# A change to a kernel

A Trainium2 kernel in raw Bass. Each change is traced through the code before it is run; then its result is given, and at the end why.

## The inputs

From the reference program:

~~~python
kernel_name = 'mk_seq_preln_d1_jaxref_r4_bfeaa9'
_drawn_inputs = setup_inputs
def setup_inputs(seed: int=0):
    np.random.seed(seed)
    _w = jnp.asarray
    def _L0_attn_setup():
        import jax, jax.numpy as jnp
        import numpy as np
        from jax import lax
        DIM = 256
        B, N = (4, 1024)
        def _rmsnorm(x, gamma):
            scale = jnp.asarray(x.shape[-1], x.dtype) ** 0.5
            norm = jnp.sqrt(jnp.sum(x * x, axis=-1, keepdims=True))
            return x / jnp.maximum(norm, 1e-12) * scale * gamma
        key = jax.random.key(seed)
        k1, k2 = jax.random.split(key)
        x = jax.random.normal(k1, (B, N, DIM), dtype=jnp.float32)
        w_qkva = jax.random.normal(k2, (3 * DIM, DIM), dtype=jnp.float32) * DIM ** (-0.5)
        gamma = jnp.ones((DIM,), dtype=jnp.float32)
        return {'x': x, 'w_qkva': w_qkva, 'gamma': gamma}
    _L0_attn_in = _L0_attn_setup()
    def _L0_ffn_setup():
        import jax, jax.numpy as jnp
        import numpy as np
        D_MODEL = 256
        HIDDEN = 1024
        NUM_ROUTED = 7
        TOP_K = 2
        def _swiglu(x_flat, wg, wu, wd):
            g = jnp.einsum('nd,edh->enh', x_flat, wg)
            u = jnp.einsum('nd,edh->enh', x_flat, wu)
            h = jax.nn.silu(g) * u
            return jnp.einsum('enh,ehd->end', h, wd)
        key = jax.random.key(seed)
        ks = jax.random.split(key, 8)
        s = 0.02
        return {'x': jax.random.normal(ks[0], (4, 512, D_MODEL), jnp.float32), 'router_w': jax.random.normal(ks[1], (NUM_ROUTED, D_MODEL), jnp.float32) * s, 'w_gate': jax.random.normal(ks[2], (NUM_ROUTED, D_MODEL, HIDDEN), jnp.float32) * s, 'w_up': jax.random.normal(ks[3], (NUM_ROUTED, D_MODEL, HIDDEN), jnp.float32) * s, 'w_down': jax.random.normal(ks[4], (NUM_ROUTED, HIDDEN, D_MODEL), jnp.float32) * s, 'sw_gate': jax.random.normal(ks[5], (1, D_MODEL, HIDDEN), jnp.float32) * s, 'sw_up': jax.random.normal(ks[6], (1, D_MODEL, HIDDEN), jnp.float32) * s, 'sw_down': jax.random.normal(ks[7], (1, HIDDEN, D_MODEL), jnp.float32) * s}
    _L0_ffn_in = _L0_ffn_setup()
    _d = {'L0_attn_x': _L0_attn_in['x'], 'L0_attn_w_qkva': _L0_attn_in['w_qkva'], 'L0_attn_gamma': _L0_attn_in['gamma'], 'L0_ffn_router_w': _L0_ffn_in['router_w'], 'L0_ffn_w_gate': _L0_ffn_in['w_gate'], 'L0_ffn_w_up': _L0_ffn_in['w_up'], 'L0_ffn_w_down': _L0_ffn_in['w_down'], 'L0_ffn_sw_gate': _L0_ffn_in['sw_gate'], 'L0_ffn_sw_up': _L0_ffn_in['sw_up'], 'L0_ffn_sw_down': _L0_ffn_in['sw_down']}
    _x0 = _d['L0_attn_x']
    _d['L0_attn_x'] = jax.random.normal(jax.random.fold_in(jax.random.key(seed), 1), (4, 1024, 256), dtype=_x0.dtype)
    del _x0
    return _d
def setup_inputs(seed=0):
    import zlib
    import numpy as np
    out = dict(_drawn_inputs(seed))
    spreads = {'L0_attn_gamma': (1.0, 0.2)}
    factors = {'L0_ffn_router_w': 4.691,
     'L0_ffn_w_gate': 3.991,
     'L0_ffn_w_up': 3.944,
     'L0_ffn_w_down': 3.948,
     'L0_ffn_sw_gate': 2.85,
     'L0_ffn_sw_up': 2.817,
     'L0_ffn_sw_down': 2.818}
    for name, (base, spread) in spreads.items():
        noise = np.random.default_rng([zlib.crc32(name.encode()), seed]).standard_normal(out[name].shape)
        drawn = base * np.exp(spread * noise) if base else spread * noise
        out[name] = jnp.asarray(drawn.astype(out[name].dtype))
    for name, factor in factors.items():
        out[name] = (out[name] * factor).astype(out[name].dtype)
    return out
~~~

## The kernel

This version passes the check below. Parts that the changes do not touch are left out, as marked.

~~~python
from contextlib import ExitStack
import concourse.bass as bass
from concourse import mybir
F32 = mybir.dt.float32
F32R = mybir.dt.float32r
F16 = mybir.dt.float16
I32 = mybir.dt.int32
ALU = mybir.AluOpType
ACT = mybir.ActivationFunctionType
AX_X = mybir.AxisListType.X
P = 128
SLOT = 256
# ... lines 13 to 16 left out
def preln_scan_moe_kernel(nc, x, w_qkva, gamma, router_w, w_gate, w_up, w_down,
                          sw_gate, sw_up, sw_down, out):
    B, S, D = x.shape
# ... lines 20 to 24 left out
    NC = N // CH
# ... lines 26 to 74 left out
    with ExitStack() as ctx:
# ... lines 76 to 196 left out
        ps = ctx.enter_context(nc.psum_tensor("ps", [P, 8, 512], F32))
# ... lines 198 to 239 left out
        lg_psum = sem("lg_psum")
        lg_ready = sem("lg_ready")
# ... lines 242 to 260 left out
        gated = sem("gated")
# ... lines 262 to 297 left out
        def raw_rows(gate, up, down):
            return (gate.rearrange("(p k) h -> p k h", p=P), up.rearrange("(p k) h -> p k h", p=P),
                    down.rearrange("(j p) d -> p j d", p=P))
# ... lines 301 to 608 left out
        def _(act):
# ... lines 610 to 695 left out
            def lone(i, between=()):
                n = slot_of(i)
                for p in range(PAIRS):
# ... lines 699 to 701 left out
                    act.wait_ge(gated, q + 1)
# ... lines 703 to 711 left out
            def slot(n, h, r=None, nxt=None, turns=(), early=False, between=()):
                for p in range(PAIRS):
# ... lines 714 to 720 left out
                    act.wait_ge(gated, q + 3)
# ... lines 722 to 737 left out
            def quad(n, h, r=None, nxt=None, turns=((2, 2), (5, 3)), early=False, between=()):
                for j in range(JH):
# ... lines 740 to 746 left out
                    act.wait_ge(gated, q + 3)
# ... lines 748 to 801 left out
        def _(pe):
# ... lines 803 to 826 left out
            def turn_h(g):
                pe.wait_ge(h_ready1, g)
                pe.wait_ge(hT_split, g)
                if g >= 4:
                    pe.wait_ge(lg_ready, g - 3)
# ... lines 832 to 845 left out
            def route(g, bank):
                pe.wait_ge(zT_ready, g + 1)
                if g >= 1:
                    pe.wait_ge(lg_ready, g)
# ... lines 850 to 912 left out
            def last_back():
                turn_back(NC - 1, 4)
            def last_routes(g):
                pe.wait_ge(res_ready, NC - 1)
                route(g, 7)
# ... lines 918 to 931 left out
            def slot(n, h, buf, m=None, between=(), down=None, skip=NS):
# ... lines 933 to 937 left out
                for p in range(PAIRS):
                    q = n * PAIRS + p
                    pe.wait_ge(gated, q + 1)
# ... lines 941 to 956 left out
                if down is None:
# ... lines 958 to 960 left out
                for p in range(PAIRS):
# ... lines 962 to 964 left out
                    if p == 0 and down is not None:
                        down()
                last.then_inc(down_psum, 1)
            def down_wide(j, both, hi, tiles=range(ST)):
                for t in tiles:
                    pe.matmul(ps[:, 4 + t, :].rearrange("p (b d) -> p b d", d=D),
                              h_hi[:, j, t * P:(t + 1) * P], both[:, :, 2, j * D:(j + 1) * D],
                              start=j == 0, stop=False)
                    last = pe.matmul(ps[:, 4 + t, 0:D], h_lo[:, j, t * P:(t + 1) * P],
                                     hi[:, 2, j * D:(j + 1) * D], start=False, stop=j == JH - 1)
                return last
            def quad(n, h, buf, m=None, between=(), skip=NS, ahead=2, wide=True, apart=False):
                pe.wait_ge(x_split, n - skip + 2)
                if m is not None:
                    for k in range(2):
                        pe.wait_ge(wlo_ready[k], m + 1)
                both, hi, lo = w_both[buf], w_hi[buf], w_lo[buf]
                for j in range(JH):
                    pe.wait_ge(gated, n * PAIRS + (j + 1))
                    if j in between:
                        between[j]()
                    for part in range(2):
                        terms = [(w, xx, kd) for kd in range(KD)
                                 for w, xx in ((hi, xs_hi), (hi, xs_lo), (lo, xs_hi))]
                        for i, (w, xx, kd) in enumerate(terms):
                            last = pe.matmul(ps[:, 2 * (j % 2) + part, :],
                                             w[:, part, kd * H + j * P:kd * H + (j + 1) * P],
                                             xx[:, h // 2, kd, :], start=i == 0, stop=i == len(terms) - 1)
                    last.then_inc(gu_psum, 1)
                if m is not None:
                    pe.wait_ge(wlo_ready[2], m + 1)
                pe.wait_ge(down_free, n + 1)
                for j in range(JH):
                    pe.wait_ge(h_ready, (n - skip) * PAIRS + (j + 3))
                    last = down_wide(j, both, hi)
                last.then_inc(down_psum, 1)
                if JH in between:
                    between[JH]()
                if ahead:
                    pe.wait_ge(x_split, n - skip + 4)
                for t in range(ST, 2 * ST):
                    for j in range(JH):
                        if wide:
                            last = down_wide(j, both, hi, (t,))
                            continue
                        terms = ((h_hi, hi), (h_hi, lo), (h_lo, hi))
                        for i, (a, w) in enumerate(terms):
                            o = ps[:, t + 4, 0:D] if apart else ps[:, 6, (t - ST) * D:(t - ST + 1) * D]
                            last = pe.matmul(o, a[:, j, t * P:(t + 1) * P],
                                             w[:, 2, j * D:(j + 1) * D], start=j == 0 and i == 0,
                                             stop=j == JH - 1 and i == len(terms) - 1)
                    if apart:
                        last.then_inc(last_psum, 1)
                    if t == ST and JH + 1 in between:
                        between[JH + 1]()
                if not apart:
                    last.then_inc(down_psum, 1)
            def lone(i):
                n = slot_of(i)
                x = unit(xs_lone, n % 4)
                w = w_lone[i]
                pe.wait_ge(xT_psum, n + 3)
                pe.wait_ge(lone_in[i], 32)
                for p in range(PAIRS):
                    q = n * PAIRS + p
                    pe.wait_ge(gated, q + 1)
                    for j in (2 * p, 2 * p + 1):
                        for part in range(2):
                            o = ps[:, 2 * (p % 2) + j % 2, part * SLOT:part * SLOT + P]
                            for kd in range(KD):
                                at = kd * H + j * P
                                last = pe.matmul(o, w[:, part, at:at + P], x[:, kd, 0:P],
                                                 start=kd == 0, stop=kd == KD - 1)
                    last.then_inc(gu_psum, 1)
                pe.wait_ge(lone_down_in[i], 16)
                pe.wait_ge(down_free, n + 1)
                for p in range(PAIRS):
                    pe.wait_ge(gated, n * PAIRS + p + 3)
                    for j in (2 * p, 2 * p + 1):
                        last = pe.matmul(ps[:, 4, 0:D], h_lone[:, j, 0:P], w[:, 2, j * D:(j + 1) * D],
                                         start=j == 0, stop=j == JH - 1)
# ... lines 1046 to 1053 stand in the diff
                quad(n, n % 4, 0, skip=0, ahead=2 if n + 2 < SA else 0, wide=False,
                     between={j: lambda cs=cs: [list_part(c) for c in cs] for j, cs in at.items()})
            for i in range(NS):
                lone(i)
            with pe.Fori(0, QUADS // 2) as i:
                for u in range(2):
                    quad(i * 4 + (R0 + 2 * u), 2 - 2 * u, u, m=i * 2 + (1 + u))
            P0 = R0 + 2 * QUADS
            with pe.Fori(0, PAIRED // 4) as i:
                for u in range(4):
                    slot(i * 4 + (P0 + u), (P0 + u) % 4, u % 2, m=i * 4 + (QUADS + 1 + u))
            quad(NB0, NB0 % 4, 0, m=TURNS + 1, wide=False)
            quad(NB0 + 2, (NB0 + 2) % 4, 0, ahead=0, wide=False, apart=True)
        @block.vector
        def _(dve):
            for s, n in ((xT_psum, 2), (gated, 2), (h_ready, 2), (down_psum, 1), (down_free, 1),
                         (y_free, 2)):
                dve.sem_inc(s, n)
            made = [0]
            def step(ins):
                made[0] += 1
                ins.then_inc(dve_step, 1)
                dve.wait_ge(dve_step, made[0])
            dve.memset(logits[:, :, E:EP], LOWEST)
            dve.memset(keep[:, :, 1:TILES], 1.0)
            step(dve.memset(keep[:, :, 0:1], 0.0))
            def collect(g, stats, signal):
                if g >= 1:
                    dve.wait_ge(signal, g)
                for k in range(CT):
                    if signal is mv1_taken and g == 0 and k % 2 == 0:
                        dve.wait_ge(x_half[k // 2], 16)
                    last = dve.bn_stats(stats[:, k, :], resid[:, g * CT + k, :])
                step(last)
            def settle(g, stats, mv, signal):
                for k in range(CT):
                    last = dve.bn_aggr(mv[:, g * CT + k, :], stats[:, k, :])
                last.then_inc(signal, 1)
                dve.wait_ge(signal, g + 1)
            def statistics(g, stats, mv, signal):
                collect(g, stats, signal)
                settle(g, stats, mv, signal)
            def collect1(g):
                if g >= 1:
                    dve.wait_ge(x_in[g], 16)
                collect(g, stats1, mv1_taken)
            def settle1(g):
                ts = slice(g * CT, (g + 1) * CT)
                if g < 2:
                    settle(g, stats1, mv1, mv1_taken)
                    dve.tensor_scalar(var1[:, ts], mv1[:, ts, 1], FLOOR, None, ALU.max).then_inc(mv1_ready, 1)
                    return
                for k in range(CT):
                    last = dve.bn_aggr(mv1[:, g * CT + k, :], stats1[:, k, :])
                last.then_inc(mv1_taken, 1)
            def statistics1(g):
                collect1(g)
                settle1(g)
            def first_rows():
                dve.wait_ge(scaled1, 1)
                for t in range(CT):
                    dve.tensor_scalar(z_all[:, t, :], resid[:, t, :], mv1[:, t, 0:1], scale1[:, t:t + 1],
                                      ALU.subtract, ALU.mult).then_inc(h_first, 1)
            def first_lo(kd, rounded, signal):
                dve.wait_ge(rounded, 1)
                dve.tensor_tensor(hT_lo[:, 0, kd, :], ps[:, 4 + kd, :], hT_hi[:, 0, kd, :].bitcast(F32),
                                  ALU.subtract).then_inc(signal, 1)
            def h_lo_part(g):
                bank = 0 if g else 4
                dve.wait_ge(hT_half, g)
                dve.tensor_tensor(hT_lo[:, g % 2, 0, :], ps[:, bank, :], hT_hi[:, g % 2, 0, :].bitcast(F32),
                                  ALU.subtract).then_inc(hT_lo_half, 1)
                dve.wait_ge(hT_rounded, g + 1)
                dve.tensor_tensor(hT_lo[:, g % 2, 1, :], ps[:, bank + 1, :], hT_hi[:, g % 2, 1, :].bitcast(F32),
                                  ALU.subtract).then_inc(hT_split, 1)
            def residual(g, bank=6, stats=True):
                dve.wait_ge(o_psum, g + 1)
                rows = resid[:, g * CT:(g + 1) * CT, :]
                back = ps[:, bank:bank + 2, :].rearrange("p b (k d) -> p (b k) d", d=D)
                dve.tensor_tensor(rows, back, rows, ALU.add).then_inc(res_ready, 1)
                if stats:
                    statistics2(g)
            def statistics2(g):
                dve.wait_ge(res_ready, g + 1)
                statistics(g, stats2, mv2, mv2_ready)
# ... lines 1139 to 1146 left out
            def take_logits(g, bank):
                dve.wait_ge(lg_psum, g + 1)
                dve.tensor_copy(logits[:, g * CT:(g + 1) * CT, 0:E],
                                ps[:, bank, 0:CT * EP].rearrange("p (k e) -> p k e", e=EP)[:, :, 0:E]
                                ).then_inc(lg_ready, 1)
# ... lines 1152 to 1214 left out
            for g in range(NC):
                if g >= 1:
                    residual(g - 1)
                if g >= 3:
                    take_logits(g - 3, 0)
# ... lines 1220 to 1236 left out
            def choose(k):
                if k == 0:
                    dve.wait_ge(lg_ready, NC)
# ... lines 1240 to 1280 left out
            def places():
# ... lines 1282 to 1288 left out
            def pair_targets():
# ... lines 1290 to 1295 left out
            def lone_places():
# ... lines 1297 to 1300 left out
            def lone_targets():
# ... lines 1302 to 1317 left out
            def find_pairs():
                step(dve.tensor_tensor(paired, tmp[:, :, :], each(pair_at), ALU.is_ge))
                step(dve.tensor_tensor(alone, tmp[:, :, :], each(lone_at), ALU.is_ge))
# ... lines 1321 to 1474 left out
            def gate(n, at, par, early, skip, up):
# ... lines 1476 to 1479 left out
                dve.tensor_tensor(h32_of(par, early), up, silu[:, par, :, :], ALU.mult).then_inc(gated, 1)
# ... lines 1481 to 1491 left out
            def slot(n, h, turns=(), nxt=None, routed=None, shared=None, early=False, between=(), skip=NS):
                for p in range(PAIRS):
                    par = p % 2
                    gate(n, p, par, early, skip, ps[:, 2 * par:2 * par + 2, SLOT:2 * SLOT])
                    if ("gated", p) in between:
                        between["gated", p]()
# ... lines 1498 to 1506 left out
                if "down" in between:
                    between["down"]()
# ... lines 1509 to 1512 left out
                if routed is not None:
                    dve.wait_ge(y_half, routed)
                    dve.tensor_tensor(y_rows[:, h % 2, :, :], ps[:, 4:6, 0:D], y_rows[:, h % 2, :, :], ALU.add
                                      ).then_inc(down_free, 1)
            def quad(n, h, turns=(), kind="pair", nxt=None, routed=None, shared=None, early=False, between=(), skip=NS,
                     apart=False):
                for j in range(JH):
                    par = j % 2
                    gate(n, j, par, early, skip, ps[:, 2 * par + 1, :].rearrange("p (j n) -> p j n", j=2))
                    if ("gated", j) in between:
                        between["gated", j]()
                    rest(n, j, par, early, skip, h_lo[:, j, :].rearrange("p (j n) -> p j n", j=2),
                         h_hi[:, j, :].rearrange("p (j n) -> p j n", j=2))
                    if j in between:
                        between[j]()
                    for at, ahead, nth in turns:
                        if j == at + 1 and kind == "pair":
                            x_lo(n + ahead - skip + 1, (h + ahead) % 4)
                    for at, ahead, nth in turns:
                        if j == at:
                            turn(n, h, ahead, nth, skip, kind)
                    if nxt is not None and j == JH - 1:
                        split_up(*nxt)
                if "down" in between:
                    between["down"]()
                if shared is not None:
                    add_wide(n, shared * ST)
                if "half" in between:
                    between["half"]()
                if shared is not None and apart:
                    for t in range(ST):
                        add_last(t, shared * ST + ST + t)
                elif shared is not None:
                    add_narrow(n + 1, shared * ST + ST)
                if routed is not None:
                    for half in range(2):
                        dve.wait_ge(y_half, routed + half)
                        dve.tensor_tensor(y_rows[:, half, :, :], ps[:, 4 + 2 * half:6 + 2 * half, 0:D],
                                          y_rows[:, half, :, :], ALU.add).then_inc(down_free, 1)
                    dve.wait_ge(down_free, n + 3)
            def lone(i, between=()):
                n = slot_of(i)
                for p in range(PAIRS):
                    par = p % 2
                    dve.wait_ge(silu_ready, n * PAIRS + p + 1)
                    if p == 0:
                        dve.wait_ge(down_psum, n + 1)
                    dve.tensor_tensor(h_lone[:, 2 * p:2 * p + 2, 0:P], ps[:, 2 * par:2 * par + 2, SLOT:SLOT + P],
                                      silu[:, par, :, 0:P], ALU.mult).then_inc(gated, 1)
                    psum = n + 2 not in LONES
                    if p == PAIRS - 2 and psum:
                        x_lo(n + 2 - lones_before(n + 2) + 1, (n + 2) % 4)
                    if p == PAIRS - 3:
                        turn(n, n % 4, 2, loads(n + 2), lones_before(n + 2), "pair" if psum else "lone")
                    if p in between:
                        between[p]()
            def choices():
                take_logits(NC - 1, 7)
                for k in range(TOP):
                    choose(k)
            def logits_and_z():
                take_logits(NC - 3, 7)
                turn_z(NC - 2)
            def move_all():
                find_over()
                move_pairs()
                move_alone()
                move_over()
                move_on()
                shift()
            def first_places(k):
                pick(k)
                halves_of(k)
            def lists(c):
                hot_rows(c)
                hot_cols(c)
            def totals_and_blocks():
                rank_totals()
                rank_blocks()
                rank_quarters()
# ... lines 1593 to 1604 stand in the diff
                6: {0: lambda: hot_rows(4), 3: lambda: hot_cols(4), 6: lambda: hot_rows(5), 7: lambda: hot_cols(5),
                    "down": lambda: lists(6), "half": lambda: lists(7)},
                8: {3: sum_lists, 6: take_lists, 7: take_targets, "down": owners}, 10: {}}
            for n in range(2, SA, 2):
                quad(n, n % 4, turns=ahead_of(n), kind="pair" if n + 2 < SA else "lone", shared=n,
                     early=n + 2 < SA, skip=0, between=betweens[n])
            for i in range(3):
                lone(i)
            lone(3, between={2: lambda: split_half(1, 0, 0), 3: lambda: split_half(1, 0, 1)})
            for i in range(4, 6):
                lone(i)
            with dve.Fori(0, QUADS // 2) as i:
                for u in range(2):
                    nth = i * (2 * LD) + loads(R0 + 2 * u + 2)
                    quad(i * 4 + (R0 + 2 * u), 2 - 2 * u, turns=((1, 2, nth), (4, 3, nth)),
                         nxt=(i * 2 + (u + 2), 1 - u), routed=i * 4 + (2 * u + 1))
            P0 = R0 + 2 * QUADS
            with dve.Fori(0, PAIRED // 4) as i:
                for u in range(4):
                    slot(i * 4 + (P0 + u), (P0 + u) % 4, turns=((1, 2, i * (2 * LD) + loads(P0 + u + 2)),),
                         nxt=(i * 4 + (QUADS + u + 2), 1 - u % 2), routed=i * 4 + (2 * QUADS + u + 1))
            dve.wait_ge(mix_ready, TOP)
            def sum_weighed(b):
                ts = slice(b * BATCH, (b + 1) * BATCH)
                dve.wait_ge(weighed, TOP * BATCH * (b + 1))
                dve.tensor_tensor(got[:, ts, 0, :], got[:, ts, 0, :], got[:, ts, 1, :], ALU.add).then_inc(summed, 1)
            def add_weighed(b):
                ts = slice(b * BATCH, (b + 1) * BATCH)
                dve.wait_ge(summed, b + 1)
                mixes[0] += BATCH
                dve.tensor_tensor(resid[:, ts, :], resid[:, ts, :], got[:, ts, 0, :], ALU.add).then_inc(mixed, BATCH)
            def mix_weighed(b):
                sum_weighed(b)
                add_weighed(b)
            quad(NB0, NB0 % 4, turns=ahead_of(NB0), shared=SA, between={
                6: lambda: mix_own(0, (0,)), 7: lambda: mix_own(0, (1,)),
                "down": lambda: (mix_own(1, (0, 1)), mix_weighed(0)), "half": lambda: mix_weighed(1)})
            quad(NB0 + 2, (NB0 + 2) % 4, shared=SA + 2, apart=True, between={
                0: lambda: sum_weighed(2), 1: lambda: add_weighed(2), 2: lambda: mix_own(2, (0,)),
                3: lambda: sum_weighed(3), 4: lambda: add_weighed(3),
                5: lambda: mix_own(2, (1,)), 6: lambda: mix_own(3, (0,)), 7: lambda: sum_weighed(4),
                "down": lambda: (add_weighed(4), mix_own(3, (1,)), mix_weighed(5))})
_INS = ['L0_attn_x', 'L0_attn_w_qkva', 'L0_attn_gamma', 'L0_ffn_router_w', 'L0_ffn_w_gate',
        'L0_ffn_w_up', 'L0_ffn_w_down', 'L0_ffn_sw_gate', 'L0_ffn_sw_up', 'L0_ffn_sw_down']
def kernel(**inputs):
    import numpy as _np
    import concourse.bacc as _bacc
    from concourse import mybir as _mybir
    from concourse.bass_utils import run_bass_kernel_spmd as _run
    nc = _bacc.Bacc("TRN2", target_bir_lowering=False, num_devices=1)
    arrays, args = {}, []
    for name in _INS:
        a = _np.ascontiguousarray(inputs[name])
        arrays[f"in_{name}_dram"] = a
        args.append(nc.dram_tensor(f"in_{name}_dram", a.shape, _mybir.dt.from_np(a.dtype), kind="ExternalInput").ap())
    shape = inputs['L0_attn_x'].shape
    args.append(nc.dram_tensor("out_0_dram", shape, _mybir.dt.float32, kind="ExternalOutput").ap())
    preln_scan_moe_kernel(nc, *args)
    r = _run(nc, [arrays], core_ids=[0])
    return r.results[0]["out_0_dram"]
~~~

## The check

Each version is built for the chip and then run in the instruction-level simulator with its race detector on. The run must end, and the outputs must be finite and agree with the reference within bounds. A version can fail by a data race, a semaphore race, a deadlock, NaN or inf, wrong values, a read of memory that it has not written, or a refusal by the build. The simulator fills memory that was never written with NaN and refuses most reads of bytes that still belong to an earlier tile.

## Change 1, to the kernel above

~~~diff
--- before.py
+++ after.py
@@ -1046,8 +1046,9 @@
                 last.then_inc(down_psum, 1)
             for k in range(3):
                 pe.wait_ge(wlo_ready[k], 1)
+            pe.wait_ge(lg_ready, NC - 3)
             quad(0, 0, 0, skip=0, wide=False, between={
-                0: last_back, 2: lambda: last_routes(NC - 3),
+                1: last_back, 2: lambda: last_routes(NC - 3),
                 5: lambda: (last_routes(NC - 2), turn_last_z()), 7: lambda: last_routes(NC - 1), JH + 1: ranks})
             for n in range(2, SA, 2):
                 at = {4: {6: [0], JH: [1]}, 6: {0: [2], 1: [3], 6: [4], JH: [5]}, 8: {0: [6], 1: [7]}}.get(n, {})
@@ -1593,12 +1594,12 @@
             def ahead_of(n):
                 return ((1, 2, loads(n + 2)), (4, 3, loads(n + 3)))
             quad(0, 0, turns=ahead_of(0), shared=0, early=True, skip=0, between={
-                ("gated", 0): lambda: statistics2(NC - 1), 3: logits_and_z, 5: lambda: take_logits(NC - 2, 7),
+                ("gated", 0): lambda: statistics2(NC - 1), 2: logits_and_z, 5: lambda: take_logits(NC - 2, 7),
                 "down": choices, "half": totals_and_blocks})
             rank_kinds()
             betweens = {
-                2: {0: places, 3: pair_targets, 5: lone_places, 6: lone_targets, 7: find_pairs,
-                    "down": move_all,
+                2: {0: places, 3: pair_targets, 5: lone_places, 6: lone_targets,
+                    "down": lambda: (find_pairs(), move_all()),
                     "half": lambda: first_places(0)},
                 4: {0: lambda: hot_rows(0), 3: lambda: hot_cols(0), 6: lambda: hot_rows(1), 7: lambda: hot_cols(1),
                     "down": lambda: (first_places(1), lists(2)), "half": lambda: lists(3)},
~~~

### Trace

1. The diff, hunk by hunk.
   - PE: adds `pe.wait_ge(lg_ready, NC - 3)` before `quad(0, ...)`, and moves `last_back` from key 0 to key 1. Touches banks 0 to 5, `gated`, `gu_psum`, `lg_ready`, `o_psum`.
   - DVE `quad(0)`: `logits_and_z` moves from key 3 to key 2. Touches bank 7, `logits`, `lg_psum`, `lg_ready`.
   - DVE `quad(2)`: `find_pairs` moves from key 7 to the head of "down". Touches `paired`, `alone`, `tmp`, `dve_step`.

2. Can the added wait be met? The loop `if g >= 3: take_logits(g - 3, 0)` runs for g = 3 to NC-1, so it takes chunks 0 to NC-4, and each signals `lg_ready` once: NC-3 increments. They follow `residual(g - 1)`, at most residual(NC-2), so none sits behind `last_back`, which is `turn_back(NC - 1, 4)`. The only printed increment of `lg_ready` is in `take_logits` on DVE, so the threshold has one in-order source. The later `route(NC-3, 7)` asks for the same value.

3. Does PE reach the moved `last_back`? For n = 0, trip j = 0 waits for `gated` 1 and j = 1 for 2. DVE opens with `(gated, 2)`, so both pass without any gate. At j = 1 the wait comes first, then `between[1]`, then the matmuls.
   DVE's key `("gated", 0)` runs `statistics2(NC-1)`, which waits for `res_ready` NC; the residual for it waits for `o_psum` NC. Its call is left out. Whether it stands before gate 0 or directly after, PE at j = 1 needs no gate. At j = 2 PE waits for 3, hence gate 0, whose PE input is the `gu_psum` of j = 0, already issued. No ring appears here.

4. What does j = 0 now overwrite sooner? It writes banks `2 * (j % 2) + part`, that is 0 and 1, before `last_back`. Printed readers of those banks are:
   - `take_logits(g-3, 0)`: the last, NC-4, is closed by the new `lg_ready` wait.
   - `h_lo_part(g)` with `bank = 0 if g else 4`, reading 0 and 1 and ending in `hT_split`. PE's last printed wait of that kind is `turn_h(NC-1)`, for `hT_split` NC-1, covering chunk NC-2. Chunk NC-1 needs NC, presumably awaited by the projection that reads `hT_lo`; those lines are left out.

   The rounding that fills `hT_hi` from the same banks precedes `hT_split`, since DVE waits for `hT_half` and `hT_rounded`. Which banks the projection and the z turns use is also left out, so this is the place with residual doubt. No printed line shows an unordered reader.

5. Do banks 4 and 5 meet trouble? `last_back` still precedes every `down_wide`. The first down matmul waits `h_ready` `(n - skip) * PAIRS + 3`, with two initial increments, so it needs `rest(0)`, which follows gate 0 and `statistics2(NC-1)` on DVE; that waits for the residual's `res_ready`. The residual's read of the bank is finished by then. At j = 1 the matmuls write banks 2 and 3, disjoint from 4.

6. Is `logits_and_z` ready at key 2? `take_logits(NC-3, 7)` waits for `lg_psum` NC-2, signalled by `last_routes(NC-3)` at PE's j = 2, before that trip's gate/up matmuls. DVE's `between[2]` follows gate 2, which needs those matmuls through the silu. So the route has been issued and depends on nothing later in DVE. Bank 7's next route, NC-2 at j = 5, waits `lg_ready` NC-2, protecting the read.

7. `turn_z(NC-2)` is left out. In PE's printed quad nothing special runs between j = 2 and j = 5, so moving from key 3 to key 2 passes no printed PE producer; only ordinary matmuls are crossed. PE's j = 3 and j = 4 waits ask for gates 1 and 2, both earlier than key 2. An Activation producer tied to gate 3 would matter, but no printed line shows one.

8. Does `find_pairs` lose its inputs? It reads `tmp`, `pair_at` and `lone_at`. Between key 7 and "down", the quad runs its turn checks (keys 1, 2, 4, 5 only) and `nxt` is None, so no printed write to `tmp` lies between. `move_all` starts with `find_over` and follows in the same tuple, so `paired` and `alone` are ready through `step`, whose `made` count follows emission order. "down" precedes `add_wide`.

9. Weighing: the riskiest new access is the j = 0 write of banks 0 and 1 ahead of `last_back`. The logits read is closed by `pe.wait_ge(lg_ready, NC - 3)`; the chunk NC-1 read rests on an unseen projection wait. Semaphore counts are unchanged and the waits form no ring. The forecast is a pass, with a bank race in 0 and 1 as the main alternative and a stall in `turn_z` behind it.

Verdict before the run: it passes the check (chance of passing: 75 in 100).

### Result

The version passed the check. It also gave the right result on a Trainium2 chip.

## Why change 1 passed

A near version failed with a data race:

~~~text
PsumBankConflict: PSUM bank conflict (core 0): DVE READ(ps) and the earlier PE WRITE(ps) both use PSUM bank 0, partitions 0-31, and nothing orders them: the earlier instruction is PE instruction #483 and engine DVE is only synchronized with PE instructions through #457.
Prior Instruction I-3519 :  PE Matmult out=[dt.float32@ps_set:[[4096, 128], [1, 512]]] in=[dt.float32r@xs_lo_55_set:[[2048, 128], [1, 512]], dt.float32r@w_both0_50_set:[[12288, 128], [1, 128]]] start_tensor_calc=False stop_tensor_calc=False tile_size=(128, 128) tile_position=(0, 0) 
[cut]
~~~

From that version to this one:

~~~diff
--- before.py
+++ after.py
@@ -1047,4 +1047,5 @@
             for k in range(3):
                 pe.wait_ge(wlo_ready[k], 1)
+            pe.wait_ge(lg_ready, NC - 3)
             quad(0, 0, 0, skip=0, wide=False, between={
                 1: last_back, 2: lambda: last_routes(NC - 3),
~~~

The place most easily broken is the first gate/up trip of `quad(0, ...)`. With `last_back` moved to key 1, the j = 0 matmuls into `ps[:, 2 * (j % 2) + part, :]`, banks 0 and 1, are issued without it in front. DVE may still have to run `take_logits(g - 3, 0)`, whose last trip reads chunk NC-4 from bank 0.

The printed waits before that do not cover this read. `turn_h(NC - 1)` waits only for `lg_ready` NC-4, which ends at chunk NC-5. The j = 0 wait `gated` 1 is met by DVE's opening increment of 2. The added `pe.wait_ge(lg_ready, NC - 3)` covers the read: the loop gives exactly NC-3 increments, in order on one engine.

The near version lacks only this line. Its message has a DVE read of bank 0 after PE instruction #483, a matmul of `xs_lo` with `w_both0`, which fits quad 0's gate/up terms. DVE was synchronized with PE only through #457. The printed part of the message names no DVE instruction. The read is likely `take_logits(NC - 4, 0)`, since the one line that differs waits for that call's increment of `lg_ready`. The PSUM page's rule decides: two engines on one bank and quadrant need a semaphore.

In the kernel before the change, `last_back` stood before the j = 0 matmuls; the body of `turn_back` is left out, so the wait that likely protected them there is not shown.

The trace in hindsight. The forecast was right. Step 4, with the count in step 2, decided it: it found the early write to bank 0 and the wait that closes the logits read. 

Step 4 left the chunk NC-1 read of banks 0 and 1 to a projection wait in left-out lines. Step 7 left `turn_z` open, and steps 3 and 5 leaned on an unseen `residual` call. The simulator pass shows no race or stall from these in that run. The separate chip result shows right values in its run.

Step 4 could have added that `turn_h(NC - 1)` stops at `lg_ready` NC-4, one short of what bank 0 needs.

To carry over. When a call is moved behind the first matmuls into a PSUM bank, list that bank's last access by each other engine and check that a wait still standing before those matmuls covers that last access, not only the one before it.
